# Expert phase: destination-index copies moved from GpSimd to VectorE, and padding rows given real spare rows at the end of the expert-sum tensor instead of an out-of-range index

A Trainium2 kernel in raw Bass, reviewed for correctness before it was run.

## The reference

~~~python
import numpy as np
import jax
import jax.numpy as jnp
def _softmax(x, axis=-1):
    return jax.nn.softmax(x, axis=axis)
def _gelu(x):
    return jax.nn.gelu(x, approximate=True)
def _silu(x):
    return jax.nn.silu(x)
def _sigmoid(x):
    return jax.nn.sigmoid(x)
def _layernorm(x, axis=-1, eps=1e-05):
    m = jnp.mean(x, axis=axis, keepdims=True)
    v = jnp.var(x, axis=axis, keepdims=True)
    return (x - m) / jnp.sqrt(v + eps)
def _scatter_add(tgt, idx, src, axis=0):
    return tgt.at[idx].add(src)
def _segment_sum(src, seg, n):
    return jax.ops.segment_sum(src, seg, n)
kernel_name = 'mk_vit_tower_d1_tok_img768_r4_8bcfc3'
def setup_inputs(seed: int=0):
    np.random.seed(seed)
    _w = jnp.asarray
    def _rec_inputs():
        import jax
        import jax.numpy as jnp
        _rk = jax.random.key(seed)
        x = 7.57192e-06 + 1.00007 * jax.random.normal(jax.random.fold_in(_rk, 1), (64, 3, 224, 224), jnp.float32)
        return x
    x = _rec_inputs()
    def _L0_tok_setup():
        import jax, jax.numpy as jnp
        import numpy as np
        B, C, H, W_IMG, P, D = (64, 3, 224, 224, 16, 192)
        N_PATCH = H // P * (W_IMG // P)
        SEQ = N_PATCH + 1
        def _patchify(x):
            b = x.shape[0]
            hp, wp = (H // P, W_IMG // P)
            x = x.reshape(b, C, hp, P, wp, P)
            x = x.transpose(0, 2, 4, 1, 3, 5)
            return x.reshape(b, hp * wp, C * P * P)
        key = jax.random.key(seed)
        k1, k2, k3, k4, k5 = jax.random.split(key, 5)
        in_feat = P * P * C
        return {'x': jax.random.normal(k1, (B, C, H, W_IMG), dtype=jnp.float32), 'W': jax.random.normal(k2, (in_feat, D), dtype=jnp.float32) * (1.0 / np.sqrt(in_feat)), 'b': jax.random.normal(k3, (D,), dtype=jnp.float32) * 0.02, 'pos_table': jax.random.normal(k4, (SEQ, D), dtype=jnp.float32) * 0.02, 'class_token': jax.random.normal(k5, (1, 1, D), dtype=jnp.float32)}
    _L0_tok_all = _L0_tok_setup()
    _L0_tok_in = {k: v for k, v in _L0_tok_all.items() if k in ('W', 'b', 'pos_table', 'class_token')}
    del _L0_tok_all
    def _L0_attn_setup():
        import jax, jax.numpy as jnp
        import numpy as np
        NUM_HEADS = 12
        N_BITS = 8
        def fake_quant(x, n_bits=N_BITS):
            qmax = 2 ** (n_bits - 1) - 1
            scale = jnp.maximum(jnp.max(jnp.abs(x)) / qmax, 1e-08)
            q = jnp.clip(jnp.round(x / scale), -qmax - 1, qmax) * scale
            return x + jax.lax.stop_gradient(q - x)
        key = jax.random.key(seed)
        ks = jax.random.split(key, 5)
        B, N, C = (8, 256, 192)
        return {'x': jax.random.normal(ks[0], (B, N, C), dtype=jnp.float32), 'w_qkv': jax.random.normal(ks[1], (3 * C, C), dtype=jnp.float32) * 0.02, 'b_qkv': jax.random.normal(ks[2], (3 * C,), dtype=jnp.float32) * 0.02, 'w_proj': jax.random.normal(ks[3], (C, C), dtype=jnp.float32) * 0.02, 'b_proj': jax.random.normal(ks[4], (C,), dtype=jnp.float32) * 0.02}
    _L0_attn_all = _L0_attn_setup()
    _L0_attn_in = {k: v for k, v in _L0_attn_all.items() if k in ('w_qkv', 'b_qkv', 'w_proj', 'b_proj')}
    del _L0_attn_all
    def _L0_ffn_setup():
        import jax, jax.numpy as jnp
        import numpy as np
        B, S, H, D, E = (4, 512, 192, 256, 8)
        TOP_K = 2
        EPS = 1e-08
        LN_EPS = 1e-05
        def _gelu(t):
            return jax.nn.gelu(t, approximate=False)
        def _layer_norm(t, gamma, beta):
            mu = jnp.mean(t, axis=-1, keepdims=True)
            var = jnp.mean(jnp.square(t - mu), axis=-1, keepdims=True)
            return (t - mu) * jax.lax.rsqrt(var + LN_EPS) * gamma + beta
        key = jax.random.key(seed)
        ks = jax.random.split(key, 8)
        x = jax.random.normal(ks[0], (B, S, H), dtype=jnp.float32)
        w1 = jax.random.normal(ks[1], (H, H // 2), dtype=jnp.float32) * 0.02
        b1 = jnp.zeros((H // 2,), dtype=jnp.float32)
        w2 = jax.random.normal(ks[2], (H // 2, E), dtype=jnp.float32) * 0.02
        b2 = jnp.zeros((E,), dtype=jnp.float32)
        a_dn = float(np.sqrt(6.0 / (H + D)))
        a_up = float(np.sqrt(6.0 / (D + H)))
        down_w = jax.random.uniform(ks[3], (E, H, D), dtype=jnp.float32, minval=-a_dn, maxval=a_dn)
        down_b = jnp.zeros((E, D), dtype=jnp.float32)
        up_w = jax.random.uniform(ks[4], (E, D, H), dtype=jnp.float32, minval=-a_up, maxval=a_up)
        gamma = jnp.ones((H,), dtype=jnp.float32)
        beta = jnp.zeros((H,), dtype=jnp.float32)
        return {'x': x, 'w1': w1, 'b1': b1, 'w2': w2, 'b2': b2, 'down_w': down_w, 'down_b': down_b, 'up_w': up_w, 'gamma': gamma, 'beta': beta}
    _L0_ffn_all = _L0_ffn_setup()
    _L0_ffn_in = {k: v for k, v in _L0_ffn_all.items() if k in ('w1', 'b1', 'w2', 'b2', 'down_w', 'down_b', 'up_w', 'gamma', 'beta')}
    del _L0_ffn_all
    return {'x': x, 'L0_tok_W': _L0_tok_in['W'], 'L0_tok_b': _L0_tok_in['b'], 'L0_tok_pos_table': _L0_tok_in['pos_table'], 'L0_tok_class_token': _L0_tok_in['class_token'], 'L0_attn_w_qkv': _L0_attn_in['w_qkv'], 'L0_attn_b_qkv': _L0_attn_in['b_qkv'], 'L0_attn_w_proj': _L0_attn_in['w_proj'], 'L0_attn_b_proj': _L0_attn_in['b_proj'], 'L0_ffn_w1': _L0_ffn_in['w1'], 'L0_ffn_b1': _L0_ffn_in['b1'], 'L0_ffn_w2': _L0_ffn_in['w2'], 'L0_ffn_b2': _L0_ffn_in['b2'], 'L0_ffn_down_w': _L0_ffn_in['down_w'], 'L0_ffn_down_b': _L0_ffn_in['down_b'], 'L0_ffn_up_w': _L0_ffn_in['up_w'], 'L0_ffn_gamma': _L0_ffn_in['gamma'], 'L0_ffn_beta': _L0_ffn_in['beta']}
def reference(x, L0_tok_W, L0_tok_b, L0_tok_pos_table, L0_tok_class_token, L0_attn_w_qkv, L0_attn_b_qkv, L0_attn_w_proj, L0_attn_b_proj, L0_ffn_w1, L0_ffn_b1, L0_ffn_w2, L0_ffn_b2, L0_ffn_down_w, L0_ffn_down_b, L0_ffn_up_w, L0_ffn_gamma, L0_ffn_beta):
    import jax
    import jax.numpy as jnp
    def _L0_tok_ref(x, W, b, pos_table, class_token):
        import jax, jax.numpy as jnp
        import numpy as np
        B, C, H, W_IMG, P, D = (64, 3, 224, 224, 16, 192)
        N_PATCH = H // P * (W_IMG // P)
        SEQ = N_PATCH + 1
        def _patchify(x):
            b = x.shape[0]
            hp, wp = (H // P, W_IMG // P)
            x = x.reshape(b, C, hp, P, wp, P)
            x = x.transpose(0, 2, 4, 1, 3, 5)
            return x.reshape(b, hp * wp, C * P * P)
        patches = _patchify(x)
        tokens = jnp.einsum('bnf,fd->bnd', patches, W) + b
        cls = jnp.broadcast_to(class_token, (x.shape[0], 1, D))
        seq = jnp.concatenate([cls, tokens], axis=1)
        return seq + pos_table[None, :, :]
    def _L0_attn_ref(x, w_qkv, b_qkv, w_proj, b_proj):
        import jax, jax.numpy as jnp
        import numpy as np
        NUM_HEADS = 12
        N_BITS = 8
        def fake_quant(x, n_bits=N_BITS):
            qmax = 2 ** (n_bits - 1) - 1
            scale = jnp.maximum(jnp.max(jnp.abs(x)) / qmax, 1e-08)
            q = jnp.clip(jnp.round(x / scale), -qmax - 1, qmax) * scale
            return x + jax.lax.stop_gradient(q - x)
        B, N, C = x.shape
        H = NUM_HEADS
        hd = C // H
        scale = hd ** (-0.5)
        qkv = jnp.einsum('bnc,oc->bno', fake_quant(x), fake_quant(w_qkv)) + b_qkv
        qkv = qkv.reshape(B, N, 3, H, hd).transpose(2, 0, 3, 1, 4)
        q, k, v = (qkv[0], qkv[1], qkv[2])
        attn = jnp.einsum('bhnd,bhmd->bhnm', fake_quant(q), fake_quant(k)) * scale
        attn = jax.nn.softmax(attn, axis=-1)
        out = jnp.einsum('bhnm,bhmd->bhnd', fake_quant(attn), fake_quant(v))
        out = out.transpose(0, 2, 1, 3).reshape(B, N, C)
        out = jnp.einsum('bnc,oc->bno', fake_quant(out), fake_quant(w_proj)) + b_proj
        return out
    def _L0_ffn_ref(x, w1, b1, w2, b2, down_w, down_b, up_w, gamma, beta):
        import jax, jax.numpy as jnp
        import numpy as np
        B, S, H, D, E = (4, 512, 192, 256, 8)
        TOP_K = 2
        EPS = 1e-08
        LN_EPS = 1e-05
        def _gelu(t):
            return jax.nn.gelu(t, approximate=False)
        def _layer_norm(t, gamma, beta):
            mu = jnp.mean(t, axis=-1, keepdims=True)
            var = jnp.mean(jnp.square(t - mu), axis=-1, keepdims=True)
            return (t - mu) * jax.lax.rsqrt(var + LN_EPS) * gamma + beta
        logits = _gelu(x @ w1 + b1) @ w2 + b2
        routing = jax.nn.softmax(logits, axis=-1)
        topv, topi = jax.lax.top_k(routing, TOP_K)
        sparse = jnp.sum(jax.nn.one_hot(topi, E, dtype=routing.dtype) * topv[..., None], axis=-2)
        sparse = sparse / (jnp.sum(sparse, axis=-1, keepdims=True) + EPS)
        z = _gelu(jnp.einsum('bsh,ehd->bsed', x, down_w) + down_b)
        expert_out = jnp.einsum('bsed,edh->bseh', z, up_w)
        moe_out = jnp.einsum('bseh,bse->bsh', expert_out, sparse)
        return _layer_norm(x + moe_out, gamma, beta)
    h = _L0_tok_ref(x, L0_tok_W, L0_tok_b, L0_tok_pos_table, L0_tok_class_token)
    h = h + _L0_attn_ref(_layernorm(h, axis=-1), L0_attn_w_qkv, L0_attn_b_qkv, L0_attn_w_proj, L0_attn_b_proj)
    h = h + _L0_ffn_ref(_layernorm(h, axis=-1), L0_ffn_w1, L0_ffn_b1, L0_ffn_w2, L0_ffn_b2, L0_ffn_down_w, L0_ffn_down_b, L0_ffn_up_w, L0_ffn_gamma, L0_ffn_beta)
    return h
_drawn_inputs = setup_inputs
def setup_inputs(seed=0):
    import zlib
    import numpy as np
    out = dict(_drawn_inputs(seed))
    spreads = {'L0_ffn_b1': (0.0, 0.1),
     'L0_ffn_b2': (0.0, 0.1),
     'L0_ffn_down_b': (0.0, 0.347),
     'L0_ffn_gamma': (1.0, 0.2),
     'L0_ffn_beta': (0.0, 0.1)}
    factors = {'L0_attn_w_qkv': 4.902, 'L0_attn_b_qkv': 4.478, 'L0_attn_w_proj': 3.942}
    for name, (base, spread) in spreads.items():
        noise = np.random.default_rng([zlib.crc32(name.encode()), seed]).standard_normal(out[name].shape)
        drawn = base * np.exp(spread * noise) if base else spread * noise
        out[name] = jnp.asarray(drawn.astype(out[name].dtype))
    for name, factor in factors.items():
        out[name] = (out[name] * factor).astype(out[name].dtype)
    return out
~~~

## The kernel before

This version passed the check below.

Parts that the change does not touch are left out, as marked.

~~~python
from contextlib import ExitStack
import numpy as np
import concourse.bass as bass
from concourse import mybir
F32 = mybir.dt.float32
BF16 = mybir.dt.bfloat16
F16 = mybir.dt.float16
I32 = mybir.dt.int32
U32 = mybir.dt.uint32
ALU = mybir.AluOpType
ACT = mybir.ActivationFunctionType
AXL = mybir.AxisListType
RMAX = bass.bass_isa.ReduceOp.max
B, C_IMG, HW, PATCH = 64, 3, 224, 16
D = 192
SIDE = HW // PATCH
SEQ = SIDE * SIDE + 1
TOK = B * SEQ
HEADS, HD = 12, 16
SLOT = 32
GRP = 3
PB = 16
NG = SIDE // 2
ROWS = 2 * B
KCH = C_IMG * PATCH * PATCH // 128
EXP, HID, GATE = 8, 256, 96
QMAX = 127.0
FLOOR = 1e-8
LN_EPS = 1e-5
TOPK_EPS = 1e-8
MAGIC = 12582912.0
D1 = D - 128
KB = D1 + 3
SPAD = 256
PCOL = 200
BLK = 512
NBLK = TOK // BLK
TAIL = TOK % 128
ZW = D + 4
TROWS = 256
REGION = (NBLK + 1) * BLK + TROWS
ZROWS = EXP * REGION + TROWS
YROWS = (NBLK + 1) * BLK
NTILES = 108
NOWHERE = 1 << 24
R = 6
LAG = 2
WSCALE = 64.0
COUPLES = B // 2
UNITS = 10
TILES = 37
ROUND = 2 * UNITS
LAST_UNIT = UNITS - 1
LASTS = 36
LAST_AT = 34
STAMP = 69
ORDER_MAX = (0, 1, 2, 6, 9, 7, 3, 8, 4, 5)
ORDER_OUT = (0, 1, 2, 3, 6, 7, 8, 9, 4, 5)
PARTS = 3 * LASTS
VP = 2 * HEADS * SLOT
VW = 2 * VP + 2 * D
def need(eng, sem, value):
    if isinstance(value, int) and value <= 0:
        return
    eng.wait_ge(sem, value)
def need_apart(eng, sem, value, tick):
    need(eng, sem, value)
    if not isinstance(value, int):
        eng.sem_inc(tick, 1)
def repeat(eng, n, body, first=1):
    for i in range(first):
        body(i, False)
# ... lines 73 to 97 left out
def columns(flat, u):
# ... lines 99 to 103 left out
    return flat[:, 24 + 6 * (u - 8):30 + 6 * (u - 8)].rearrange("p (b y) -> p b y", y=3)[:, :, 2]
def places(u):
    if u < 6:
        return [(k, 12 * (u % 2) + 6 * (k // 2) + 2 * (u // 2) + k % 2) for k in range(4)]
# ... lines 108 to 133 left out
def reduce_maxima(dve, p, bank, n, link, row):
    link(dve.tensor_reduce(p.col(row, 0, n), bank[0:n, 0:128], op=ALU.max, axis=AXL.X))
    link(dve.tensor_scalar(p.diag[0:n, 0:n], p.idf[0:n, 0:n], p.col(row, 0, n), None, ALU.mult))
def make_link(eng, sem, start=0):
    count = [start]
    def link(ins):
        count[0] += 1
        ins.then_inc(sem, 1)
        eng.wait_ge(sem, count[0])
    return link
class Program:
    def __init__(self, nc, ctx, ins, out):
        self.nc, self.ins, self.out = nc, ins, out
        self.ctx = ctx
        self.early, self.earlier = ExitStack(), []
        f = F32
        sb = self.sb
        self.hD = nc.dram_tensor("h_rows", (B, SEQ, D), F32, kind="Internal").ap()
        self.h2D = nc.dram_tensor("h2_rows", (B, SEQ, D), F32, kind="Internal").ap()
        self.qD = nc.dram_tensor("q_ints", (COUPLES, 128, 2 * GRP, SEQ), BF16, kind="Internal").ap()
        self.kD = nc.dram_tensor("k_ints", (COUPLES, 128, 2 * GRP, SEQ), BF16, kind="Internal").ap()
        self.vD = nc.dram_tensor("v_ints", (COUPLES, 128, VW), BF16, kind="Internal").ap()
        self.idf = sb("ident_f32", [128, 128], f)
        self.idb = sb("ident_bf16", [128, 128], BF16)
        self.sc = sb("scalars", [128, 48], f)
        self.wp0 = sb("w_proj_q0", [128, D], BF16)
        self.wp1 = sb("w_proj_q1", [KB, D], BF16)
        self.base = sb("list_base", [128, EXP], F32)
        self.ones3 = sb("ones_f32", [3, 128], f)
        self.diag = sb("maxima_diagonal", [3, 3], f)
        self.posD = nc.dram_tensor("positions_and_bias", (SEQ - 1, D), F32, kind="Internal").ap()
        self.zs = nc.dram_tensor("listed_rows", (ZROWS, ZW), F32, kind="Internal").ap()
        self.yD = nc.dram_tensor("expert_sums", (2 * YROWS, D), F32, kind="Internal").ap()
    def sb(self, name, shape, dt, ctx=None):
        return (ctx or self.ctx).enter_context(self.nc.sbuf_tensor(name, shape, dt))
    def ps(self, name, shape, dt, ctx):
        return ctx.enter_context(self.nc.psum_tensor(name, shape, dt))
    def sems(self, ctx, prefix, names):
        sems = [ctx.enter_context(self.nc.semaphore(f"{prefix}_{n}")) for n in names.split()]
        if ctx is self.early:
            self.earlier += sems
        return sems
    def far(self, ctx, name, shape, dt):
        return ctx.enter_context(self.nc.sbuf_tensor(name, shape, dt, side="right"))
    def col(self, n, p0=0, p1=128):
        return self.sc[p0:p1, n:n + 1]
(C_ZMAX, C_WMAX, C_PMAX, C_SX, C_SW, C_SP, C_IX, C_IW, C_IP, C_SXW, C_QM, C_KM, C_VM, C_SQ, C_SK, C_SV,
 C_IQ, C_IK, C_IV, C_CQ, C_CK, C_CV, C_ALPHA, C_NALPHA, C_LMIN, C_SA, C_LNSA, C_IALPHA, C_SAV, C_OM, C_SO,
 C_IO, C_CO, C_SOUT, C_TMP, C_MQ, C_CQK, C_MIN, C_EPS, C_ISOUT, C_ONES, C_TOP) = range(42)
def embed(p):
    nc, I = p.nc, p.ins
    with ExitStack() as c:
        x_tile = p.sb("x_tile", [ROWS, 2, C_IMG, PATCH, HW], F32, c)
        w_tok = p.sb("w_tok", [128, KCH, D], F32, c)
        posb = p.sb("posb", [ROWS, 2, SIDE, D], F32, c)
        table = posb[0:2 * NG, 1]
        bias = p.sb("tok_bias", [2 * NG, D], F32, c)
        xs = p.sb("x_patches", [ROWS, 2, KCH * 128], F32, c)
        xt = p.sb("x_transposed", [128, 2, KCH * ROWS], F32, c)
        st6 = p.sb("bn6", [ROWS, SIDE, 6], F32, c)
# ... lines 194 to 202 left out
        NT = NG * SIDE
        EARLY = NT - SIDE
# ... lines 205 to 264 left out
        def gpsimd(pool):
            pool.memset(p.idf[:], 0.0).then_inc(id_s, 1)
            pool.wait_ge(id_s, 1)
            pool.affine_select(out=p.idf[:], in_=p.idf[:], compare_op=ALU.not_equal, fill=1.0, base=0,
                               pattern=[[-1, 128]], channel_multiplier=1).then_inc(id_s, 1)
            pool.wait_ge(id_s, 2)
            pool.tensor_copy(p.idb[:], p.idf[:]).then_inc(id_s, 1)
            pool.memset(p.ones3[:], 1.0).then_inc(id_s, 1)
            pool.iota(p.base[:], pattern=[[REGION, EXP]], base=0, channel_multiplier=0,
                      allow_small_or_imprecise_dtypes=True).then_inc(id_s, 1)
            for g in range(NG):
                s = g % 2
# ... lines 277 to 404 left out
def normalise(p):
    nc, I = p.nc, p.ins
    NT = NG * SIDE
    with ExitStack() as c:
        PAIRS = B // PB
# ... lines 410 to 424 left out
        DOUBLES = ([((q, j), (q, j + 1)) for q in range(PAIRS) for j in (0, 2)]
                   + [((q, 4), (q + 1, 4)) for q in range(0, PAIRS, 2)])
        ND = len(DOUBLES)
        CUTS = [ND * w // (SIDE // 2) for w in range(SIDE // 2 + 1)]
# ... lines 429 to 434 left out
        TURNS = NG * SIDE // 2
        FROM = SIDE // 2
# ... lines 437 to 637 left out
def attend_maxima(p):
    nc = p.nc
    with ExitStack() as c:
# ... lines 641 to 663 left out
        with nc.Block() as block:
# ... lines 665 to 685 left out
            def _(pool):
# ... lines 687 to 693 left out
                def integers(n, s, i, g):
# ... lines 695 to 697 left out
                    need_apart(pool, y_ready, 6 * n + g + 1, tick_p)
                    pool.tensor_scalar(qk[:, s, g], y[:, g % 2], p.col(C_MQ), None, ALU.subtract).then_inc(used, 1)
                def copies(n, s):
                    need_apart(pool, qk_done, 6 * (n - 1), tick_p)
                    for x, xl, rows in ((p.x0, xl0, 128), (p.x1, xl1, KB)):
                        v = x[:, bass.ds(2 * n, 2), :]
                        to = xl[:, s].rearrange("p (k m t) -> p k m t", k=2, m=2)
                        pool.tensor_copy(to[:, 0], v[:, :, 128:192]).then_inc(x_ready, 1)
                        pool.tensor_copy(to[:, 1, :, 0:60].rearrange("p m (o t) -> p m o t", t=5),
                                         v[:, :, 192:SEQ].rearrange("p m (o t) -> p m o t", o=1).broadcast_to(
# ... lines 708 to 858 left out
            def _(act):
                alpha = act.alloc_register("alpha")
                act.reg_load(alpha, p.sc[0:1, C_ALPHA:C_ALPHA + 1].bitcast(I32))
                def body(n, s, h, turn, last):
                    for w in range(UNITS):
                        need(act, exp_done, units_back(n, w, 2))
                        act.wait_ge(nb_ready, (UNITS + 1) * n + w + 1 + lasts_before(ORDER_MAX, w + 1))
                        for k, to in places(ORDER_MAX[w]):
                            act.activation(gone[:, w % 2, k], ps[(turn + w) % 3][:, k, 0:SEQ], ACT.Exp, scale=alpha,
                                           bias=nb[:, s, to:to + 1],
                                           accum_out=p.lsum[:, bass.ds(n * TILES + to, 1)]).then_inc(exp_done, 1)
                couples(act, body)
            @block.vector
# ... lines 872 to 908 left out
def attend(p):
    nc = p.nc
    FIRST = 4
    over = p.earlier
    with ExitStack() as c0:
# ... lines 914 to 919 left out
        def place_second(sp, a, m, lo, hi, sem):
            to = p.qD[lo:hi, SLOT * a + HD:SLOT * a + HD + 3, :, 128:192].rearrange("n k (g m) t -> m (k g) n t", m=2)[m]
            sp.dma_start(to, turned[72 + 9 * a:81 + 9 * a, lo:hi, 64 * m:64 * m + 64]).then_inc(sem, 16)
        def place_last(sp, a, k, m, j, sem):
            lo, hi = spans[j]
            to = p.qD[lo:hi, SLOT * a + HD + k, :, 192:SEQ].rearrange("n (g m) t -> m n g t", m=2)[m]
            rows = last_rows[j][k * (hi - lo):(k + 1) * (hi - lo), 64 * m + 15 * a:64 * m + 15 * a + 15]
            sp.dma_start(to, rows.rearrange("n (g t) -> n g t", t=5)).then_inc(sem, 16)
        with ExitStack() as c:
            t0 = p.sb("shift", [128, COUPLES, TILES], F32, c)
# ... lines 930 to 939 left out
            with nc.Block() as block:
# ... lines 941 to 969 left out
                def _(pe):
# ... lines 971 to 974 left out
                    for j, (lo, hi) in enumerate(spans):
                        pe.wait_ge(split, j + 1)
                        nc.tensor.transpose(pl[j][:], last_parts[j][:].rearrange("p k n -> p (k n)"), p.idb[:]).then_inc(turn, 1)
                        for n in range(lo, hi):
                            nc.tensor.transpose(pt[n // 8][:, n % 8, :], parts[:, n], p.idb[:]).then_inc(turn, 1)
                @block.vector
                def _(dve):
# ... lines 982 to 989 left out
                    for j, (lo, hi) in enumerate(spans):
# ... lines 991 to 1008 left out
                        if j == 0:
                            dve.wait_ge(turn, FIRST + 1)
                            dve.tensor_copy(last_rows[0][:], pl[0][:]).then_inc(out_v, 1)
                            dve.tensor_copy(turned[:, 0:FIRST], pt[0][:, 0:FIRST]).then_inc(out_v, 1)
                            dve.wait_ge(red, 2)
# ... lines 1014 to 1018 left out
                    dve.wait_ge(turn, FIRST + 2)
                    dve.tensor_copy(last_rows[1][:], pl[1][:]).then_inc(out_v, 1)
                    dve.wait_ge(turn, 8 + 2)
                    dve.tensor_copy(turned[:, FIRST:8], pt[0][:, FIRST:8]).then_inc(out_v, 1)
# ... lines 1023 to 1028 left out
        with ExitStack() as c:
# ... lines 1030 to 1047 left out
            ON_POOL = (1, 3, 5, 7, 8)
# ... lines 1049 to 1303 left out
def landed(i, nt):
    return 16 * i + 16 if nt == 4 else 16 * i + 32
def chain_from(eng, sem, base):
    count = [0]
    def link(ins):
        count[0] += 1
        ins.then_inc(sem, 1)
        eng.wait_ge(sem, base + count[0])
    return link
def spread_tiles(a, nt):
    return a.rearrange("p (o d) -> p o d", o=1).broadcast_to([a.shape[0], nt, a.shape[1]])
def project(p, c):
    nc, I = p.nc, p.ins
    Z = 4
# ... lines 1318 to 1363 left out
    RA, RB = 10, 4
# ... lines 1365 to 1382 left out
    def gpsimd(pool):
        pool.memset(p.lg[:], 0.0).then_inc(init, 1)
        pool.memset(p.nmr2[:], 0.0).then_inc(init, 1)
        pool.memset(p.rstd2[:], 0.0).then_inc(init, 1)
        pool.memset(ones[:], 1.0).then_inc(init, 1)
        pool.memset(lower[:], 1.0).then_inc(init, 1)
        pool.iota(place[:], pattern=[[YROWS, 2], [128, 4 * (NBLK + 1)]], base=0, channel_multiplier=1,
                  allow_small_or_imprecise_dtypes=True).then_inc(init, 1)
        pool.wait_ge(init, 6)
        pool.affine_select(out=upper[:], in_=ones[:], compare_op=ALU.is_gt, fill=0.0, base=0,
                           pattern=[[1, 128]], channel_multiplier=-1).then_inc(init, 1)
        pool.affine_select(out=lower[:], in_=lower[:], compare_op=ALU.is_gt, fill=0.0, base=0,
                           pattern=[[1, EXP], [-1, EXP]], channel_multiplier=0).then_inc(init, 1)
        pool.wait_ge(init, 8)
        last_row = pool.alloc_register("last_listed_row")
        pool.reg_mov(last_row, ZROWS - 1)
        def body(n, s, i, nt):
            pool.wait_ge(zbs, n + 1)
            need_apart(pool, rb, RB * (n + 1), tick_p)
            for a, z in enumerate((za, zb)):
                for t, rows in tiles(nt):
                    pool.indirect_dma_start(p.zs[:, :], bass.IndirectOffsetOnAxis(ap=idx[0:rows, s, 4 * a + t:4 * a + t + 1], axis=0),
                                            z[0:rows, s, t, :], None, bounds_check=last_row,
                                            oob_is_err=False).then_inc(sent[s], 16)
        blocks(pool, body, Z)
    def scalar(act):
        act.wait_ge(p.gate_in, 96)
        act.wait_ge(init, 8)
        def hidden(n, nt):
            act.wait_ge(gh, n + 1)
            need(act, lg, n)
            act.activation(hid[:, 0:width(nt)], pg[0:GATE, 0:width(nt)], ACT.Gelu, bias=b1[:]).then_inc(hs, 1)
        def body(n, s, i, nt):
# ... lines 1416 to 1437 left out
            ins.then_inc(zbs, 1)
            act.wait_ge(zt, n + 1)
            need(act, gh, n)
            act.copy(zt0[:, 0:m], pt[:, 0, 0:m]).then_inc(ztc, 1)
# ... lines 1442 to 1444 left out
    def tensor(pe):
        pe.wait_ge(p.gate_in, 96)
        pe.wait_ge(bch, 10)
        pe.wait_ge(init, 8)
        def output(n, s, nt):
            s = s % 2
# ... lines 1451 to 1480 left out
        def body(n, s, i, nt):
# ... lines 1482 to 1492 left out
            for t, rows in tiles(nt):
                nc.tensor.transpose(pt[:, 0, t * 128:t * 128 + rows], za[0:rows, s, t, 0:128], p.idf[0:rows, 0:rows])
                last = nc.tensor.transpose(pt[0:D1, 1, t * 128:t * 128 + rows], za[0:rows, s, t, 128:D], p.idf[0:rows, 0:rows])
            last.then_inc(zt, 1)
        blocks(pe, body, Z)
        gate(NBLK, 3)
# ... lines 1499 to 1501 left out
    def vector(dve):
        def quantise(n, s, m):
# ... lines 1504 to 1507 left out
            need(dve, pj, n - 1)
            dve.tensor_scalar(oq0[:, s % 2, 0:m], yo0[:, 0:m], MAGIC, None, ALU.subtract).then_inc(oq, 1)
            dve.tensor_scalar(oq1[0:D1, s % 2, 0:m], yo1[:, 0:m], MAGIC, None, ALU.subtract).then_inc(oq, 1)
        def choose(n, s, nt):
            link = chain_from(dve, ra, RA * n)
# ... lines 1513 to 1531 left out
            if nt == 4:
                dve.tensor_scalar(both[:], rank[:], 2.0, None, ALU.is_lt).then_inc(chosen, 1)
            dve.tensor_scalar(sel[:, 0], rank[:], 0.0, None, ALU.is_equal).then_inc(ra, 1)
            dve.tensor_scalar(sel[:, 1], rank[:], 1.0, None, ALU.is_equal).then_inc(ra, 1)
            dve.wait_ge(ra, RA * n + 8)
            more = 0
# ... lines 1538 to 1583 left out
        link(dve.memset(mv[:], 1.0))
        dve.wait_ge(init, 8)
        def body(n, s, i, nt):
            b = s % 2
# ... lines 1588 to 1612 left out
            dve.scalar_tensor_tensor(out=p.nmr2[:, at], in0=mv[:, 0:nt, 0], scalar=-1.0, in1=p.rstd2[:, at],
                                     op0=ALU.mult, op1=ALU.mult).then_inc(nms, 1)
            if not is_block(n, [0, 1]):
                choose(n - 2, s, 4)
                index(n - 2, (s - 2) % Z, i - 1 if s < 2 else i, 4)
# ... lines 1618 to 1626 left out
def plan(p, c, far):
# ... lines 1628 to 1631 left out
    pidu = p.far(far, "pad_start", [1, 8], I32)
    nt = p.far(far, "list_tiles", [128, 8], F32)
    ends = p.far(far, "list_ends", [128, 9], F32)
    offs = p.far(far, "list_offset", [128, 8], F32)
    step = p.far(far, "offset_steps", [128, 7], F32)
    done = p.far(far, "list_is_over", [1, 8, NTILES], F32)
    lead = p.far(far, "over_sum_after_lag", [1, LAG + NTILES], F32)
    code = p.far(far, "tile_experts_f", [1, NTILES // R], F32)
    tmp = p.far(far, "tile_tmp", [1, 7, NTILES], F32)
    add = p.far(far, "tile_add", [1, NTILES], F32)
    live = p.far(far, "tile_is_used", [1, NTILES], F32)
    row = p.far(far, "tile_row_f", [1, NTILES], F32)
    e = p.far(far, "gate_exp", [128, NT4, EXP], F32)
    r1 = p.far(far, "gate_row", [128, NT4], F32)
    pb = p.far(far, "second_prob", [128, NBLK + 1, 4], F32)
    s1 = p.far(far, "prob_sum", [128, NBLK + 1, 4], F32)
    pc = p.ps("total", [128, 8], F32, c)
    init, chain, tot, starts, go, ex, gchain = p.sems(p.ctx, "g", "init chain tot starts go ex gchain")
    lab = p.lab[:].rearrange("p (n a t) -> p n a t", a=2, t=4)
    weights = [(p.dw0, p.dh0, p.dl0), (p.uw, p.uh, p.ul)]
    flat = lambda w: w.rearrange("p e h -> p (e h)")
    by_tile = lambda a: a.rearrange("p (k o) -> p k o", o=1).broadcast_to([1, a.shape[1], NTILES])
    by_list = lambda a, n: a.rearrange("p (o t) -> p o t", o=1).broadcast_to([1, n, NTILES])
    def start(pool):
        pool.iota(p.tile[:], pattern=[[1, NTILES]], base=0, channel_multiplier=0, allow_small_or_imprecise_dtypes=True).then_inc(init, 1)
        pool.memset(p.pad[:], 0.0).then_inc(init, 1)
        pool.wait_ge(init, 2)
        pool.memset(p.pad[:, :, D:D + 1], float(NOWHERE)).then_inc(init, 1)
    def sync(sp):
        sp.wait_ge(init, 3)
        def pad(first):
            sp.dma_start(p.zs[first, :].rearrange("(q t) d -> q t d", t=2), p.pad[:]).then_inc(p.padded, 16)
        pad(slice(EXP * REGION, EXP * REGION + TROWS))
        sp.wait_ge(starts, 1)
        for k in range(EXP):
            first = sp.value_load(pidu[0:1, k:k + 1], min_val=0, max_val=ZROWS - TROWS)
            pad(bass.ds(first, TROWS))
    def tensor(pe):
        pe.wait_ge(p.counted, 1)
        nc.tensor.matmul(pc[:], p.ones[:], p.seen[:], start=True, stop=True).then_inc(tot, 1)
    def scalar(act):
        act.wait_ge(p.wts, 80)
        act.wait_ge(p.oq, 2 * (NBLK + 1))
        act.activation(p.d1a[:], flat(p.dw1[:]), ACT.Copy, scale=WSCALE).then_inc(p.hi, 1)
        for w, h, _ in weights:
            act.activation(h[:], flat(w[:]), ACT.Copy, scale=WSCALE).then_inc(p.hi, 1)
    def vector(dve):
        link = make_link(dve, chain)
        dve.wait_ge(init, 3)
        dve.wait_ge(tot, 1)
        link(dve.tensor_copy(cnt[:], pc[:]))
        link(dve.tensor_tensor(pidx[:], cnt[0:1], p.base[0:1], ALU.add))
        link(dve.tensor_copy(pidu[:], pidx[:]))
        dve.sem_inc(starts, 1)
        link(dve.tensor_scalar(nt[:], cnt[:], TROWS - 1.0, 1.0 / TROWS, ALU.add, ALU.mult))
        link(dve.tensor_scalar(nt[:], nt[:], -0.5 + 0.5 / TROWS, MAGIC, ALU.add, ALU.add))
        link(dve.tensor_scalar(nt[:], nt[:], MAGIC, None, ALU.subtract))
        link(dve.memset(ends[:], 0.0))
        for k in range(8):
            link(dve.tensor_tensor(ends[:, k + 1:k + 2], ends[:, k:k + 1], nt[:, k:k + 1], ALU.add))
        link(dve.tensor_scalar(offs[:], ends[:, 0:8], -float(TROWS), None, ALU.mult))
        link(dve.tensor_tensor(offs[:], offs[:], p.base[:], ALU.add))
        link(dve.tensor_tensor(step[:], offs[:, 1:8], offs[:, 0:7], ALU.subtract))
        link(dve.tensor_tensor(done[:], by_list(p.tile[:], 8), by_tile(ends[0:1, 1:9]), ALU.is_ge))
        link(dve.tensor_tensor(tmp[:], done[:, 0:7], by_tile(step[0:1]), ALU.mult))
        link(dve.tensor_reduce(add[:], tmp[:].rearrange("p k t -> p t k"), op=ALU.add, axis=AXL.X))
        link(dve.tensor_scalar(row[:], p.tile[:], float(TROWS), offs[0:1, 0:1], ALU.mult, ALU.add))
        link(dve.tensor_tensor(row[:], row[:], add[:], ALU.add))
        link(dve.tensor_scalar(live[:], done[:, 7], -1.0, 1.0, ALU.mult, ALU.add))
        link(dve.tensor_tensor(row[:], row[:], live[:], ALU.mult))
        link(dve.tensor_scalar(add[:], done[:, 7], float(EXP * REGION), None, ALU.mult))
        link(dve.tensor_tensor(p.trow[:], row[:], add[:], ALU.add))
        link(dve.memset(lead[:], 0.0))
        link(dve.tensor_reduce(lead[:, LAG:], done[:, 0:7].rearrange("p k t -> p t k"), op=ALU.add, axis=AXL.X))
        link(dve.tensor_copy(code[:], lead[:, 0:NTILES:R]))
        for k in range(1, LAG + R):
            at = lead[:, k:k + NTILES - R + 1:R]
            link(dve.scalar_tensor_tensor(out=code[:], in0=at, scalar=float(EXP ** k), in1=code[:], op0=ALU.mult, op1=ALU.add))
        link(dve.tensor_copy(p.texp[:], code[:]))
        dve.sem_inc(p.tabled, 1)
        dve.memset(p.zin[:, :, :, ZW:256], 0.0).then_inc(p.cleared, 1)
        dve.wait_ge(p.wts, 80)
        dve.wait_ge(p.hi, 1)
# ... lines 1715 to 1726 left out
    def gates_vector(dve):
# ... lines 1728 to 1738 left out
        link(dve.tensor_tensor(s1f, r1[:], pbf, ALU.add))
        link(dve.tensor_scalar(s1f, s1f, TOPK_EPS, None, ALU.add))
        link(dve.reciprocal(s1f, s1f))
        link(dve.tensor_scalar(s1f, s1f, 1.0 / WSCALE, None, ALU.mult))
        link(dve.tensor_tensor(p.wa[:], r1[:], s1f, ALU.mult))
        link(dve.tensor_tensor(p.wb[:], pbf, s1f, ALU.mult))
        dve.sem_inc(p.weighed, 1)
    return start, sync, tensor, scalar, vector, gates_scalar, gates_vector
def experts_of(eng, p, i, k0=0):
    v = eng.value_load(p.texp[0:1, bass.ds(i, 1)], min_val=0, max_val=EXP ** (LAG + R) - 1)
    return {k: (v // EXP ** (k + LAG)) % EXP for k in range(k0, R)}
def experts(p, c, far):
    nc = p.nc
    T = TROWS // 128
    G = ZB = 3
    NEXT = 2
    zin = p.zin = p.far(far, "z_tile", [128, R, T, 256], F32)
    to = p.far(far, "row_places", [128, R, T], I32)
    zh = p.far(far, "z_hi", [128, ZB, 2, TROWS], F16)
    zl = p.far(far, "z_lo", [128, ZB, TROWS], F16)
    g = p.far(far, "g", [128, 2, 2, TROWS], F32)
    gh = p.far(far, "g_hi", [128, G, 2, TROWS], F16)
    gl = p.far(far, "g_lo", [128, G, 2, TROWS], F16)
    y = p.far(far, "y_tile", [128, R, T, D], F32)
    pt = [p.ps(f"zt{k}", [128, 2, TROWS], F32, c) for k in range(ZB)]
    pd = [p.ps(f"dn{k}", [128, 2, TROWS], F32, c) for k in range(2)]
    pu = [p.ps(f"up{k}", [128, T, TROWS], F32, c) for k in range(2)]
    (zt, zhs, zls, dn, gs, ghs, gls, up, ys, pl, tick_p, tick_s) = p.sems(
        p.ctx, "h", "zt zhs zls dn gs ghs gls up ys pl tick_p tick_s")
    z_in = p.sems(p.ctx, "h", " ".join(f"z_in{k}" for k in range(R)))
    sent = p.sems(p.ctx, "h", " ".join(f"sent{k}" for k in range(R)))
    NB = NTILES // R
    p.summed = sent
    def in_advance(step, i, k, last):
        if k + NEXT < R:
            step(i, k + NEXT)
        elif not last:
            step(i + 1, k + NEXT - R)
    def sync(sp):
        sp.wait_ge(p.cleared, 1)
        sp.wait_ge(p.tabled, 1)
        sp.wait_ge(p.padded, 16 * 9)
        sp.wait_ge(p.sent[0], 128 * (NBLK // 4) + 96)
        for s in range(1, 4):
            sp.wait_ge(p.sent[s], 128 * (NBLK // 4))
        def body(i, last):
            for k in range(R):
                j = R * i + k
                start = sp.value_load(p.trow[0:1, bass.ds(j, 1)], min_val=0, max_val=ZROWS - TROWS)
                need_apart(sp, zt, j + 1 - R, tick_s)
                need_apart(sp, pl, j + 1 - R, tick_s)
                sp.dma_start(zin[:, k, :, 0:ZW], p.zs[bass.ds(start, TROWS), :].rearrange("(p t) d -> p t d", t=T)).then_inc(z_in[k], 16)
        repeat(sp, NB, body)
    def gpsimd(pool):
        def places(i, k):
            need_apart(pool, z_in[k], 16 * i + 16, tick_p)
            need_apart(pool, sent[k], 16 * T * i, tick_p)
            pool.tensor_copy(to[:, k], zin[:, k, :, D:D + 1].rearrange("p t o -> p (t o)")).then_inc(pl, 1)
        def send(i, k):
            j = R * i + k
            need_apart(pool, ys, j + 1, tick_p)
            need_apart(pool, pl, j + 1, tick_p)
            for t in range(T):
                pool.indirect_dma_start(p.yD[:, :], bass.IndirectOffsetOnAxis(ap=to[:, k, t:t + 1].bitcast(U32), axis=0),
                                        y[:, k, t, :], None, bounds_check=last_row, oob_is_err=False).then_inc(sent[k], 16)
        AHEAD = R - 2
        last_row = pool.alloc_register("last_sum_row")
        pool.reg_mov(last_row, 2 * YROWS - 1)
        for k in range(AHEAD):
            places(0, k)
        def body(i, last):
            for k in range(R):
                if k + AHEAD < R:
                    places(i, k + AHEAD)
                elif not last:
                    places(i + 1, k + AHEAD - R)
                send(i, k)
        repeat(pool, NB, body)
    def tensor(pe):
        def rows_in(i, k):
            j = R * i + k
            pe.wait_ge(z_in[k], 16 * i + 16)
            need(pe, zls, 2 * (j + 1 - ZB))
            for t in range(T):
                cols = slice(t * 128, (t + 1) * 128)
                nc.tensor.transpose(pt[k % ZB][:, 0, cols], zin[:, k, t, 0:128], p.idf[:])
                last = nc.tensor.transpose(pt[k % ZB][:, 1, cols], zin[:, k, t, 128:256], p.idf[:])
            last.then_inc(zt, 1)
        def down(i, k, e):
            j = R * i + k
            b = k % 2
            pe.wait_ge(zls, 2 * j + 2)
            need(pe, gs, 2 * (j - 1))
            for m in range(2):
                o = pd[b][:, m]
                cols = bass.ds(e * HID + m * 128, 128)
                nc.tensor.matmul(o, p.dh0[:, cols], zh[:, k % ZB, 0], start=True, stop=False)
                nc.tensor.matmul(o, p.dh0[:, cols], zl[:, k % ZB], start=False, stop=False)
                nc.tensor.matmul(o, p.dl0[:, cols], zh[:, k % ZB, 0], start=False, stop=False)
                nc.tensor.matmul(o, p.d1a[:, cols], zh[:, k % ZB, 1], start=False, stop=False)
                last = nc.tensor.matmul(o, p.d1b[:, cols], zh[:, k % ZB, 1], start=False, stop=True)
            last.then_inc(dn, 1)
        def back_up(i, k, e):
            j = R * i + k
            b = k % 2
            pe.wait_ge(gls, j + 1)
            need(pe, ys, j - 1)
            for t in range(T):
                rows = slice(t * 128, (t + 1) * 128)
                first = True
                for m in range(2):
                    cols = bass.ds(e * 2 * D + m * D, D)
                    for w, v in ((p.uh, gh), (p.uh, gl), (p.ul, gh)):
                        last = nc.tensor.matmul(pu[b][:, t, 0:D], v[:, k % G, m, rows], w[:, cols], start=first,
                                                stop=(m == 1 and w is p.ul))
                        first = False
            last.then_inc(up, 1)
        for k in range(NEXT):
            rows_in(0, k)
# ... lines 1858 to 1860 left out
        def body(i, last):
            e = experts_of(pe, p, i, -LAG)
            for k in range(R):
                in_advance(rows_in, i, k, last)
                down(i, k, e[k])
                if k >= LAG:
                    back_up(i, k - LAG, e[k - LAG])
                elif not (isinstance(i, int) and i == 0):
                    back_up(i - 1, k - LAG + R, e[k - LAG])
            if last:
# ... lines 1871 to 1873 left out
    def scalar(act):
        def hi(i, k):
            j = R * i + k
            act.wait_ge(zt, j + 1)
            need(act, dn, j + 1 - ZB)
            act.copy(zh[:, k % ZB], pt[k % ZB][:]).then_inc(zhs, 1)
        def gelu(i, k, e):
            j = R * i + k
            act.wait_ge(dn, j + 1)
            need(act, gls, j - 1)
            for m in range(2):
                act.activation(g[:, k % 2, m], pd[k % 2][:, m], ACT.Gelu,
                               scale=1.0 / WSCALE, bias=p.db[:, bass.ds(e * 2 + m, 1)]).then_inc(gs, 1)
        def out(i, k):
            j = R * i + k
            act.wait_ge(up, j + 1)
            need(act, sent[k], 16 * T * i)
            act.copy(y[:, k], pu[k % 2][:, :, 0:D]).then_inc(ys, 1)
        for k in range(NEXT):
            hi(0, k)
        act.wait_ge(p.tabled, 1)
        def body(i, last):
            e = experts_of(act, p, i)
            for k in range(R):
                in_advance(hi, i, k, last)
                gelu(i, k, e[k])
                if k >= LAG:
                    out(i, k - LAG)
                elif not (isinstance(i, int) and i == 0):
                    out(i - 1, k - LAG + R)
            if last:
                for k in range(R - LAG, R):
                    out(i, k)
        repeat(act, NB, body, 2)
    def vector(dve):
        def rest_of_z(i, k):
            j = R * i + k
            dve.wait_ge(zhs, j + 1)
            need(dve, dn, j + 1 - ZB)
            b = k % ZB
            dve.tensor_tensor(zl[:, b], pt[b][:, 0], zh[:, b, 0], ALU.subtract).then_inc(zls, 1)
            dve.tensor_tensor(zh[D1:128, b, 1], pt[b][0:D1, 1], zh[0:D1, b, 1], ALU.subtract).then_inc(zls, 1)
        def split_g(i, k):
            j = R * i + k
            b = k % 2
            dve.wait_ge(gs, 2 * j + 2)
            need(dve, up, j + 1 - G)
            dve.tensor_copy(gh[:, k % G], g[:, b]).then_inc(ghs, 1)
            dve.wait_ge(ghs, j + 1)
            dve.tensor_tensor(gl[:, k % G], g[:, b], gh[:, k % G], ALU.subtract).then_inc(gls, 1)
        for k in range(NEXT):
            rest_of_z(0, k)
        def body(i, last):
            for k in range(R):
                in_advance(rest_of_z, i, k, last)
                split_g(i, k)
        repeat(dve, NB, body)
    return sync, gpsimd, tensor, scalar, vector
def finish(p, c):
    nc, I = p.nc, p.ins
    S = 4
    gam = p.sb("gamma", [128, D], F32, c)
    bet = p.sb("beta", [128, D], F32, c)
    ya = p.sb("sum_a", [128, S, 4, D], F32, c)
    yb = p.sb("sum_b", [128, S, 4, D], F32, c)
    h2 = p.sb("h2_in", [128, S, 4, D], F32, c)
    z = p.sb("z_in", [128, S, 4, D], F32, c)
    dga = p.sb("first_diagonals", [128, 2, 4, 128], F32, c)
    dgb = p.sb("second_diagonals", [128, 2, 4, 128], F32, c)
    pw = [p.ps(f"weighted{k}", [128, 4, 256], F32, c) for k in range(S)]
    y = p.sb("y_rows", [128, S, 4, D], F32, c)
    st6 = p.sb("bn6c", [128, 4, 6], F32, c)
    mv = p.sb("mv3", [128, 2, 4, 2], F32, c)
    ve = p.sb("ve3", [128, 2, 4], F32, c)
    half = p.sb("half3", [128, 4], F32, c)
    rs3 = p.sb("rstd3", [128, 2, 4], F32, c)
    (init, w_in, diag, wsum, rsum, sts, ags, ves, rsd, scaled, based, ys, zd, tick_v, tick_t, tick_p) = p.sems(
        p.ctx, "i", "init w_in diag wsum rsum sts ags ves rsd scaled based ys zd tick_v tick_t tick_p")
    h_in = p.sems(p.ctx, "i", "h_in0 h_in1 h_in2 h_in3")
    a_in = p.sems(p.ctx, "i", "a_in0 a_in1 a_in2 a_in3")
    b_in = p.sems(p.ctx, "i", "b_in0 b_in1 b_in2 b_in3")
    o_out = p.sems(p.ctx, "i", "o_out0 o_out1 o_out2 o_out3")
    src, dst = rows_of(p.h2D), rows_of(p.out)
    def spans(nt):
        return [(slice(0, 4), 128)] if nt == 4 else [(slice(0, 2), 128), (slice(2, 3), TAIL)]
    def sync(sp):
# ... lines 1960 to 1966 left out
        for sem in p.summed:
            sp.wait_ge(sem, 16 * (TROWS // 128) * (NTILES // R))
        def body(n, s, i, nt):
            need(sp, wsum, n - 3)
            load_rows(sp, a_in[s], ya, s, p.yD[0:YROWS, :], n, nt)
            load_rows(sp, b_in[s], yb, s, p.yD[YROWS:2 * YROWS, :], n, nt)
            if not is_block(n, range(S)):
                need(sp, zd, n - 3)
                need(sp, based, n - 3)
                load_rows(sp, h_in[s], h2, s, src, n, nt)
        blocks(sp, body, S)
    def gpsimd(pool):
        pool.memset(half[:], -0.5).then_inc(init, 1)
        pool.wait_ge(init, 1)
        pool.wait_ge(w_in, 32)
        def body(n, s, i, nt):
# ... lines 1983 to 2003 left out
    def scalar(act):
# ... lines 2005 to 2011 left out
        def store(n, s, nt):
            act.wait_ge(ys, n + 1)
            store_rows(act, o_out[s], dst, n, y, s, nt)
        act.wait_ge(p.weighed, 1)
# ... lines 2016 to 2037 left out
    def vector(dve):
# ... lines 2039 to 2041 left out
        def output(n, s, nt):
# ... lines 2043 to 2046 left out
            for t, rows in tiles(nt):
                ins = dve.scalar_tensor_tensor(out=y[0:rows, s, t], in0=pw[s][0:rows, t, 0:D], scalar=rs3[0:rows, b, t:t + 1],
                                               in1=y[0:rows, s, t], op0=ALU.mult, op1=ALU.add)
            ins.then_inc(ys, 1)
        def body(n, s, i, nt):
            b = s % 2
# ... lines 2053 to 2066 left out
            dve.wait_ge(ags, n + 2)
            dve.tensor_scalar(ve[:, b, 0:nt], mv[:, b, 0:nt, 1], LN_EPS, None, ALU.add).then_inc(ves, 1)
            for t, rows in tiles(nt):
                ins = dve.scalar_tensor_tensor(out=pw[s][0:rows, t, 0:D], in0=pw[s][0:rows, t, 0:D], scalar=mv[0:rows, b, t, 0:1],
# ... lines 2071 to 2077 left out
def build(nc, ins, out):
    with ExitStack() as ctx:
        p = Program(nc, ctx, ins, out)
        with ExitStack() as c:
# ... lines 2082 to 2096 left out
            far = lambda name, shape, dt: mid.enter_context(nc.sbuf_tensor(name, shape, dt, side="right"))
# ... lines 2098 to 2100 left out
            far = lambda name, shape, dt: after.enter_context(nc.sbuf_tensor(name, shape, dt, side="right"))
# ... lines 2102 to 2210 left out
_INS = ["x", "L0_tok_W", "L0_tok_b", "L0_tok_pos_table", "L0_tok_class_token", "L0_attn_w_qkv", "L0_attn_b_qkv",
        "L0_attn_w_proj", "L0_attn_b_proj", "L0_ffn_w1", "L0_ffn_b1", "L0_ffn_w2", "L0_ffn_b2", "L0_ffn_down_w",
        "L0_ffn_down_b", "L0_ffn_up_w", "L0_ffn_gamma", "L0_ffn_beta"]
def kernel(**inputs):
# ... lines 2215 to 2218 left out
    for name in _INS:
        a = np.ascontiguousarray(inputs[name])
        arrays[f"in_{name}"] = a
        ins[name] = nc.dram_tensor(f"in_{name}", a.shape, mybir.dt.from_np(a.dtype), kind="ExternalInput").ap()
    out = nc.dram_tensor("out_rows", (B, SEQ, D), F32, kind="ExternalOutput").ap()
# ... lines 2224 to 2227 left out
~~~

## The change

The expert loop scatters each 256-row tile of results into `yD` through indices carried in column D of the listed rows. The change takes the index conversion off GpSimd and gives it to VectorE, so that GpSimd only issues scatters. Padding rows used to carry `NOWHERE` and were dropped by a bounds check. They now carry indices of 256 extra rows behind the two real halves of `yD`, numbered so that no index repeats within a tile, and the bounds check and its register go away.

~~~diff
--- before.py
+++ after.py
@@ -41,9 +41,8 @@
 REGION = (NBLK + 1) * BLK + TROWS
 ZROWS = EXP * REGION + TROWS
 YROWS = (NBLK + 1) * BLK
 NTILES = 108
-NOWHERE = 1 << 24
 R = 6
 LAG = 2
 WSCALE = 64.0
 COUPLES = B // 2
@@ -162,9 +161,9 @@
         self.ones3 = sb("ones_f32", [3, 128], f)
         self.diag = sb("maxima_diagonal", [3, 3], f)
         self.posD = nc.dram_tensor("positions_and_bias", (SEQ - 1, D), F32, kind="Internal").ap()
         self.zs = nc.dram_tensor("listed_rows", (ZROWS, ZW), F32, kind="Internal").ap()
-        self.yD = nc.dram_tensor("expert_sums", (2 * YROWS, D), F32, kind="Internal").ap()
+        self.yD = nc.dram_tensor("expert_sums", (2 * YROWS + TROWS, D), F32, kind="Internal").ap()
     def sb(self, name, shape, dt, ctx=None):
         return (ctx or self.ctx).enter_context(self.nc.sbuf_tensor(name, shape, dt))
     def ps(self, name, shape, dt, ctx):
         return ctx.enter_context(self.nc.psum_tensor(name, shape, dt))
@@ -1655,9 +1654,10 @@
     def start(pool):
         pool.iota(p.tile[:], pattern=[[1, NTILES]], base=0, channel_multiplier=0, allow_small_or_imprecise_dtypes=True).then_inc(init, 1)
         pool.memset(p.pad[:], 0.0).then_inc(init, 1)
         pool.wait_ge(init, 2)
-        pool.memset(p.pad[:, :, D:D + 1], float(NOWHERE)).then_inc(init, 1)
+        pool.iota(p.pad[:, :, D:D + 1].rearrange("p t o -> p (t o)"), pattern=[[1, 2]], base=2 * YROWS, channel_multiplier=2,
+                  allow_small_or_imprecise_dtypes=True).then_inc(init, 1)
     def sync(sp):
         sp.wait_ge(init, 3)
         def pad(first):
             sp.dma_start(p.zs[first, :].rearrange("(q t) d -> q t d", t=2), p.pad[:]).then_inc(p.padded, 16)
@@ -1762,10 +1762,10 @@
     y = p.far(far, "y_tile", [128, R, T, D], F32)
     pt = [p.ps(f"zt{k}", [128, 2, TROWS], F32, c) for k in range(ZB)]
     pd = [p.ps(f"dn{k}", [128, 2, TROWS], F32, c) for k in range(2)]
     pu = [p.ps(f"up{k}", [128, T, TROWS], F32, c) for k in range(2)]
-    (zt, zhs, zls, dn, gs, ghs, gls, up, ys, pl, tick_p, tick_s) = p.sems(
-        p.ctx, "h", "zt zhs zls dn gs ghs gls up ys pl tick_p tick_s")
+    (zt, zhs, zls, dn, gs, ghs, gls, up, ys, pl, tick_p, tick_s, tick_v) = p.sems(
+        p.ctx, "h", "zt zhs zls dn gs ghs gls up ys pl tick_p tick_s tick_v")
     z_in = p.sems(p.ctx, "h", " ".join(f"z_in{k}" for k in range(R)))
     sent = p.sems(p.ctx, "h", " ".join(f"sent{k}" for k in range(R)))
     NB = NTILES // R
     p.summed = sent
@@ -1789,31 +1789,16 @@
                 need_apart(sp, pl, j + 1 - R, tick_s)
                 sp.dma_start(zin[:, k, :, 0:ZW], p.zs[bass.ds(start, TROWS), :].rearrange("(p t) d -> p t d", t=T)).then_inc(z_in[k], 16)
         repeat(sp, NB, body)
     def gpsimd(pool):
-        def places(i, k):
-            need_apart(pool, z_in[k], 16 * i + 16, tick_p)
-            need_apart(pool, sent[k], 16 * T * i, tick_p)
-            pool.tensor_copy(to[:, k], zin[:, k, :, D:D + 1].rearrange("p t o -> p (t o)")).then_inc(pl, 1)
-        def send(i, k):
-            j = R * i + k
-            need_apart(pool, ys, j + 1, tick_p)
-            need_apart(pool, pl, j + 1, tick_p)
-            for t in range(T):
-                pool.indirect_dma_start(p.yD[:, :], bass.IndirectOffsetOnAxis(ap=to[:, k, t:t + 1].bitcast(U32), axis=0),
-                                        y[:, k, t, :], None, bounds_check=last_row, oob_is_err=False).then_inc(sent[k], 16)
-        AHEAD = R - 2
-        last_row = pool.alloc_register("last_sum_row")
-        pool.reg_mov(last_row, 2 * YROWS - 1)
-        for k in range(AHEAD):
-            places(0, k)
         def body(i, last):
             for k in range(R):
-                if k + AHEAD < R:
-                    places(i, k + AHEAD)
-                elif not last:
-                    places(i + 1, k + AHEAD - R)
-                send(i, k)
+                j = R * i + k
+                need_apart(pool, ys, j + 1, tick_p)
+                need_apart(pool, pl, j + 1, tick_p)
+                for t in range(T):
+                    pool.indirect_dma_start(p.yD[:, :], bass.IndirectOffsetOnAxis(ap=to[:, k, t:t + 1].bitcast(U32), axis=0),
+                                            y[:, k, t, :], None).then_inc(sent[k], 16)
         repeat(pool, NB, body)
     def tensor(pe):
         def rows_in(i, k):
             j = R * i + k
@@ -1920,14 +1905,19 @@
             need(dve, up, j + 1 - G)
             dve.tensor_copy(gh[:, k % G], g[:, b]).then_inc(ghs, 1)
             dve.wait_ge(ghs, j + 1)
             dve.tensor_tensor(gl[:, k % G], g[:, b], gh[:, k % G], ALU.subtract).then_inc(gls, 1)
+        def places(i, k):
+            need_apart(dve, z_in[k], 16 * i + 16, tick_v)
+            need_apart(dve, sent[k], 16 * T * i, tick_v)
+            dve.tensor_copy(to[:, k], zin[:, k, :, D:D + 1].rearrange("p t o -> p (t o)")).then_inc(pl, 1)
         for k in range(NEXT):
             rest_of_z(0, k)
         def body(i, last):
             for k in range(R):
                 in_advance(rest_of_z, i, k, last)
                 split_g(i, k)
+                places(i, k)
         repeat(dve, NB, body)
     return sync, gpsimd, tensor, scalar, vector
 def finish(p, c):
     nc, I = p.nc, p.ins
~~~

## The check

The check is the build for the chip, then a run in the instruction-level simulator with its race detector on. The run must end, and the outputs must be finite and agree with the reference within bounds. The ways it can end:

A. it passes
B. a data race: two accesses to the same memory (SBUF, PSUM or DRAM) that nothing orders, a PSUM bank conflict among them
C. a semaphore race: a wait that different increments can meet, or an increment or clear that is not ordered with a wait and can change what the wait sees
D. deadlock or hang: instructions wait on each other for ever, whether the build finds the cycle, the simulator stops, or the run times out
E. NaN or inf turns up in an output or on the way
F. wrong values: finite, but they differ from the reference by more than the check allows
G. a read of memory that was never written or still holds another tile's data, or an access out of bounds
H. the build refuses the kernel: no space, an operand or instruction that the hardware rules do not allow, or a check of the builder such as low-precision accumulation
I. the chip stops the program with an error

## The review, before the run

**Index range.** NBLK = 24, so YROWS = 12800 and `yD` now has 25600 + 256 rows. Real places reach 12800 + 128·99 + 127 = 25599. The pad iota gives 25600 + 2q + t, at most 25855. Every index is in bounds without the check. All values are exact in fp32, and VectorE already converts fp32 to int32 in `tensor_copy(pidu[:], pidx[:])`.

**Pad initialisation.** The memset of `p.pad`, `pool.wait_ge(init, 2)`, the iota and `sp.wait_ge(init, 3)` keep the old order and counts. The `p t o -> p (t o)` view is the form already used on `zin`.

**`pl`.** VectorE is now its only incrementer, with one increment per tile. SP waits for j+1-R and Pool for j+1. Safe.

**`to[:, k]`.** VectorE overwrites it after `sent[k]` reaches 32·i, which is both scatters of every earlier trip. Pool cannot add to `sent[k]` for this trip before `pl` reaches j+1. The wait is exact.

**`zin` column D.** VectorE reads it after `z_in[k]` reaches 16i+16. The next load into the slot waits for both `zt` and `pl`. The VectorE memset covers only columns 196 to 255. Safe.

**Deadlock.** `places(j)` needs the scatter of j-6, so `out(j-6)`, which ACT runs at step j-4. That needs PE at step j-4 and VectorE's `rest_of_z(j-4)` (VectorE step j-6) and `split_g(j-6)`. Both lie behind VectorE at step j. `rest_of_z(j+2)` needs load j+2, hence `pl` at j-3, given at step j-4. At start-up, loads 0 to 5 need nothing. No cycle.

**fp16 path.** Column 192 also passes through the transpose into `zh[64:128, b, 1]`. 25855 fits fp16, and VectorE overwrites those partitions as before.

**Duplicates inside one DMA.** Pad row r of a list has index 25600 + r, and one tile holds at most one copy of each r. The t=0 and t=1 scatters of a tile therefore have distinct rows.

**Spare rows across tiles: least trust.** Used tiles number at most floor((25216 + 8·255)/256) = 106, while NTILES is 108. At least tiles 106 and 107 are wholly padding. Both read `EXP * REGION` and both scatter to rows 25600 to 25855. Previously they wrote nothing.

The t=0 scatters of tiles 106 and 107 now write the same 128 rows, and so do the t=1 scatters. Before scatter 107, Pool waits only for `need_apart(pool, ys, j + 1, tick_p)` and `pl`. `out(107)` waits for `sent[5]` ≥ 544, which is tile 101. Nothing waits for `sent[4]` to reach 576 before 107 is issued. All unused tiles fewer than six apart are in this position, and so is a partial last tile of expert 7 followed by them.

The Trainium skill, "DMA: Bandwidth & Descriptors", says that two DMAs on one queue are not ordered and that only the completion semaphore orders them. This is therefore an unordered write-write pair in DRAM. The values are identical (expert 7 on zero rows) and `finish` reads only the first 2·YROWS rows, so the numbers would be right. A detector goes by order and not by value.

The earlier version shows that a scatter is not counted as touching its whole tensor. SP's pad writes to `zs` run beside the Pool scatters into `zs` and passed. If the detector follows the actual rows and does not take one queue as ordered, it reports this pair. If it ignores the indexed side or trusts queue order, the kernel passes. No line of code closes the question.

**Smaller risks.** One more semaphore, `tick_v`, counts against the limit, and the total is not visible. `indirect_dma_start` without `bounds_check` relies on its default.

A 41%, B 47%, C 2%, D 2%, E 1%, F 2%, G 2%, H 2%, I 1%.

Forecast: B.

## The result

The version failed with a data race.

~~~text
RaceCondition: Single-core race (core 0)
WRITE(expert_sums) without proper synchronization with prior op WRITE(expert_sums) that updates h_sent3 to 144, but this WRITE only waited on h_sent3 >= 128 since its last clear or decrement (352 increments before that are not counted). Both are SDMA packets (numbered per (queue, engine) ring, over the whole run, in the order their producers registered them): prior is packet #252 on SWDGE queue 0 (qPoolDynamic) engine 9; current is packet #254 on SWDGE queue 0 (qPoolDynamic) engine 0: different SDMA engines of one queue, and nothing but a waited semaphore orders packets across engines. Remedy: [cut]
Prior Instruction I-15142 :  PL DMACopy out=[dt.float32@expert_sums_set:[[192, 25856], [1, 192]]] in=[dt.float32@y_tile_set+1152:[[2304, 128], [1, 192]], dt.uint32@row_places_set+6:[[12, 128], [1, 1]], R[Pool_last_index_15140]] queue=qPoolDynamic mode=Copy oob_is_err=True cce_op=AluOpType.bypass single_packet=False ant_dge_precooked=False  update:S[h_sent3]+=16
Current Instruction I-15154 :  PL DMACopy out=[dt.float32@expert_sums_set:[[192, 25856], [1, 192]]] in=[dt.float32@y_tile_set+1536:[[2304, 128], [1, 192]], dt.uint32@row_places_set+8:[[12, 128], [1, 1]], R[Pool_last_index_15152]] queue=qPoolDynamic mode=Copy oob_is_err=True cce_op=AluOpType.bypass single_packet=False ant_dge_precooked=False  update:S[h_sent4]+=16
~~~

## The repair

A later version passed the same check. Against the failing version:

~~~diff
--- before.py
+++ after.py
@@ -36,18 +36,19 @@
 BLK = 512
 NBLK = TOK // BLK
 TAIL = TOK % 128
 ZW = D + 4
 TROWS = 256
 REGION = (NBLK + 1) * BLK + TROWS
 ZROWS = EXP * REGION + TROWS
 YROWS = (NBLK + 1) * BLK
 NTILES = 108
+NOWHERE = 1 << 24
 R = 6
 LAG = 2
 WSCALE = 64.0
 COUPLES = B // 2
 UNITS = 10
 TILES = 37
 ROUND = 2 * UNITS
 LAST_UNIT = UNITS - 1
 LASTS = 36
@@ -156,19 +157,19 @@
         self.idb = sb("ident_bf16", [128, 128], BF16)
         self.sc = sb("scalars", [128, 48], f)
         self.wp0 = sb("w_proj_q0", [128, D], BF16)
         self.wp1 = sb("w_proj_q1", [KB, D], BF16)
         self.base = sb("list_base", [128, EXP], F32)
         self.ones3 = sb("ones_f32", [3, 128], f)
         self.diag = sb("maxima_diagonal", [3, 3], f)
         self.posD = nc.dram_tensor("positions_and_bias", (SEQ - 1, D), F32, kind="Internal").ap()
         self.zs = nc.dram_tensor("listed_rows", (ZROWS, ZW), F32, kind="Internal").ap()
-        self.yD = nc.dram_tensor("expert_sums", (2 * YROWS + TROWS, D), F32, kind="Internal").ap()
+        self.yD = nc.dram_tensor("expert_sums", (2 * YROWS, D), F32, kind="Internal").ap()
     def sb(self, name, shape, dt, ctx=None):
         return (ctx or self.ctx).enter_context(self.nc.sbuf_tensor(name, shape, dt))
     def ps(self, name, shape, dt, ctx):
         return ctx.enter_context(self.nc.psum_tensor(name, shape, dt))
     def sems(self, ctx, prefix, names):
         sems = [ctx.enter_context(self.nc.semaphore(f"{prefix}_{n}")) for n in names.split()]
         if ctx is self.early:
             self.earlier += sems
         return sems
@@ -1649,20 +1650,19 @@
     lab = p.lab[:].rearrange("p (n a t) -> p n a t", a=2, t=4)
     weights = [(p.dw0, p.dh0, p.dl0), (p.uw, p.uh, p.ul)]
     flat = lambda w: w.rearrange("p e h -> p (e h)")
     by_tile = lambda a: a.rearrange("p (k o) -> p k o", o=1).broadcast_to([1, a.shape[1], NTILES])
     by_list = lambda a, n: a.rearrange("p (o t) -> p o t", o=1).broadcast_to([1, n, NTILES])
     def start(pool):
         pool.iota(p.tile[:], pattern=[[1, NTILES]], base=0, channel_multiplier=0, allow_small_or_imprecise_dtypes=True).then_inc(init, 1)
         pool.memset(p.pad[:], 0.0).then_inc(init, 1)
         pool.wait_ge(init, 2)
-        pool.iota(p.pad[:, :, D:D + 1].rearrange("p t o -> p (t o)"), pattern=[[1, 2]], base=2 * YROWS, channel_multiplier=2,
-                  allow_small_or_imprecise_dtypes=True).then_inc(init, 1)
+        pool.memset(p.pad[:, :, D:D + 1], float(NOWHERE)).then_inc(init, 1)
     def sync(sp):
         sp.wait_ge(init, 3)
         def pad(first):
             sp.dma_start(p.zs[first, :].rearrange("(q t) d -> q t d", t=2), p.pad[:]).then_inc(p.padded, 16)
         pad(slice(EXP * REGION, EXP * REGION + TROWS))
         sp.wait_ge(starts, 1)
         for k in range(EXP):
             first = sp.value_load(pidu[0:1, k:k + 1], min_val=0, max_val=ZROWS - TROWS)
             pad(bass.ds(first, TROWS))
@@ -1784,26 +1784,28 @@
         def body(i, last):
             for k in range(R):
                 j = R * i + k
                 start = sp.value_load(p.trow[0:1, bass.ds(j, 1)], min_val=0, max_val=ZROWS - TROWS)
                 need_apart(sp, zt, j + 1 - R, tick_s)
                 need_apart(sp, pl, j + 1 - R, tick_s)
                 sp.dma_start(zin[:, k, :, 0:ZW], p.zs[bass.ds(start, TROWS), :].rearrange("(p t) d -> p t d", t=T)).then_inc(z_in[k], 16)
         repeat(sp, NB, body)
     def gpsimd(pool):
+        last_row = pool.alloc_register("last_sum_row")
+        pool.reg_mov(last_row, 2 * YROWS - 1)
         def body(i, last):
             for k in range(R):
                 j = R * i + k
                 need_apart(pool, ys, j + 1, tick_p)
                 need_apart(pool, pl, j + 1, tick_p)
                 for t in range(T):
                     pool.indirect_dma_start(p.yD[:, :], bass.IndirectOffsetOnAxis(ap=to[:, k, t:t + 1].bitcast(U32), axis=0),
-                                            y[:, k, t, :], None).then_inc(sent[k], 16)
+                                            y[:, k, t, :], None, bounds_check=last_row, oob_is_err=False).then_inc(sent[k], 16)
         repeat(pool, NB, body)
     def tensor(pe):
         def rows_in(i, k):
             j = R * i + k
             pe.wait_ge(z_in[k], 16 * i + 16)
             need(pe, zls, 2 * (j + 1 - ZB))
             for t in range(T):
                 cols = slice(t * 128, (t + 1) * 128)
                 nc.tensor.transpose(pt[k % ZB][:, 0, cols], zin[:, k, t, 0:128], p.idf[:])
~~~

## Which parts matter

Each of these was run through the same check:

- only the part of the repair at lines 45 to 45 (from `R = 6`) of the failing version: failed with a data race, as before
- only the part of the repair at lines 1793 to 1793 (from `def body(i, last):`) of the failing version: failed with a data race, as before
- the repair without its part at lines 165 to 165 (from `self.yD = nc.dram_tensor("expert_sums", (2 * YROWS + TROWS, D), F32, k`) of the failing version: passed the check
- the repair without its part at lines 1658 to 1659 (from `pool.iota(p.pad[:, :, D:D + 1].rearrange("p t o -> p (t o)"), pattern=`) of the failing version: passed the check

## Why

Every padded row now has a real destination, and those destinations are shared between tiles. The iota with `base=2 * YROWS, channel_multiplier=2` numbers the 256 pad rows 25600 to 25855. SP copies the same `p.pad` behind each of the eight lists and to `EXP * REGION`. Two tiles that both hold padding can therefore name the same row of `yD`. Before the change these rows carried `NOWHERE` and were dropped by `bounds_check=last_row, oob_is_err=False`.

Nothing orders scatters of nearby tiles. Pool waits only for `need_apart(pool, ys, j + 1, tick_p)` and `pl`. Behind those stand `need(act, sent[k], 16 * T * i)` on ScalarE and the same count in `places`, which cover earlier trips only.

The message can be counted out. Each trip adds 32 to `sent[k]`. `finish` waits for 16 · 2 · 18 = 576 on each, so the loop does not clear them. The value 144 is thus the ninth increment: trip 4, t = 0. The `y_tile` offset 1152 = 3 · 384 gives k = 3, tile 27. The offset 1536 gives k = 4, tile 28. The wait for 128 is 32 · 4, four finished trips.

The packet numbers agree. The previous phase issues 24 · 8 + 6 = 198 scatters, and 252 − 198 = 54 = 2 · 27, 254 − 198 = 56 = 2 · 28. This takes numbering from 0, one packet per scatter on each engine, and no other GpSimd DMA in the lines left out.

At least 99 tiles are in use, since 25216 / 256 = 98.5. Tiles 27 and 28 are therefore used tiles. The most likely pair is the partly filled last tile of one list and the only tile of the next. Their padding can start at different offsets, so the same spare row can sit in different partitions. That fits engines 9 and 0. The tool does not print the row.

The cure is the scatter with `bounds_check=last_row, oob_is_err=False`, together with the register holding `2 * YROWS - 1`. An index of 25600 or more is then dropped, so the shared writes no longer exist. This is a real cure. The scatters stay unordered, but real rows keep distinct places.

The runs separate the rest. The register lines alone, and `NOWHERE` alone, fail as before, since nothing uses them. The repair passes without the smaller `yD`. It also passes without the restored pad memset, because 25600 to 25855 already lie beyond `last_row`. Leaving out both together was not run, nor was the scatter line without its register. Moving `places` to VectorE and adding `tick_v` remain in the repaired version, so they are not the fault.

The evidence does not settle what made the 352 earlier increments on that semaphore, or whether the wholly padded tiles at the end would also be reported.

## On a chip

The race is real on a chip: the Trainium skill, "DMA: Bandwidth & Descriptors", says nothing orders DMAs across the 16 engines except a waited completion semaphore. The output should still be unharmed, because the contested rows lie at or beyond row `2 * YROWS` and `finish`, in the lines shown, loads only `p.yD[0:YROWS, :]` and `p.yD[YROWS:2 * YROWS, :]`. That follows from the code; no chip run is shown.

## The review in hindsight

The review chose the right letter and named the right place. The deciding step was to follow the spare-row indices across tiles and then list what Pool waits for before a scatter. It found that those waits do not cover the `sent` increments of a tile fewer than six back. Its inference that the detector follows the actual rows fits the report, which comes only at tile 28.

One real gap remains. It looked for the collision only in wholly padded tiles and in "a partial last tile of expert 7" followed by them. The reported pair lies in trip 4, far from the end. The loop `for k in range(EXP):` around `pad(bass.ds(first, TROWS))` puts the same 256 indices behind every list, so a list of 1 to 255 rows following a partly filled tile collides as well.

The sentence "The values are identical (expert 7 on zero rows)" holds for the tiles it was written about but does not carry over to such pairs. Tiles of two experts put different results into the row, because `bias=p.db[:, bass.ds(e * 2 + m, 1)]` depends on the expert. The numbers are safe only because nobody reads those rows, which the review also said.

The queue-order question it left open, at 41% for a pass, was narrower for such pairs: rows at different partition offsets need not land on the same engine, so even an order within each engine's ring would not have excused them.

## What to carry to other kernels

When dropped writes are replaced by writes into spare rows, treat the spare rows as a shared buffer: list every DMA that can name the same row, and find the completion semaphore that orders each pair. Indices that are unique within one scatter say nothing about the next scatter. Rows that nobody reads still count as a race in the check, and dropping them by a bounds check removes the write itself.
